# A change to a kernel

A Trainium2 kernel in raw Bass. Each change is traced through the code before it is run; then its result is given, and at the end why.

## The inputs

From the reference program:

~~~python
kernel_name = 'mk_xattn_ffn_d1_seqx_r8_5e5ba4'
~~~

The reference program's inputs, by name, type and shape:

~~~text
x: float32 [4, 256, 256]
ctx_512: float32 [4, 256, 64]
L0_xattn_Wq: float32 [64, 64]
L0_xattn_Wk: float32 [64, 64]
L0_xattn_gamma_raw: float32 []
L0_ffn_gate_w: float32 [256, 8]
L0_ffn_fc1_w: float32 [8, 256, 256]
L0_ffn_fc1_b: float32 [8, 256]
L0_ffn_fc2_w: float32 [8, 256, 256]
L0_ffn_fc2_b: float32 [8, 256]
L0_ffn_alpha: float32 [8]
~~~

## The kernel

This version passes the check below. Parts that the changes do not touch are left out, as marked.

~~~python
from contextlib import ExitStack
from math import erf, exp, pi
from concourse import mybir
P = 128
ALU = mybir.AluOpType
ACT = mybir.ActivationFunctionType
AX = mybir.AxisListType
F32 = mybir.dt.float32
# ... lines 9 to 22 stand in the diff
def normal_density(z):
    return exp(-z * z / 2) / (2 * pi) ** 0.5
def normal_quantile(share):
    low, high = -8.0, 8.0
    for _ in range(60):
        middle = (low + high) / 2
        if (1 + erf(middle / 2 ** 0.5)) / 2 < share:
            low = middle
        else:
            high = middle
    return low
def small_columns(experts, chunks):
    return [("gamma", 1), ("alpha", experts), ("gate_w", chunks * experts), ("b1", experts * chunks),
            ("identity", P), ("expert", experts), ("above", 8 * ROUNDS), ("split", 2)]
def xattn_moe_program(nc, x, attn, small, w, b2, out):
    HID = x.shape[2]
    D = attn.shape[0]
    TOKENS = attn.shape[1] - 2 * D
    EXPERTS = w.shape[1]
    N = HID
    BATCHES = TOKENS // N
    TILES = N // P
    CH = HID // P
    STEPS = BATCHES * EXPERTS
    SIM_SCALE = 1.0 / ((D // HEADS) ** 0.5 * HEADS)
    TOP_K = max(1, int(N * TOP_K_RATIO))
    ALL_ROUNDS = (TOP_K + 7) // 8
    LAST = (TOP_K - 1) % 8
    WINDOW = 8 * ROUNDS
    MIDDLE = TOP_K - (WINDOW + 1) / 2
    Z = normal_quantile(1 - (MIDDLE + 0.5) / N)
    SIGMA = (pi / 2) ** 0.5 / N ** 2
    PER_COUNT = DAMPING * SIGMA / (N * normal_density(Z))
    with ExitStack() as ctx:
        def sb(name, shape, dt=F32):
            return ctx.enter_context(nc.sbuf_tensor(name, shape, dt))
        def bank(name):
            return ctx.enter_context(nc.psum_tensor(name, [P, 512], F32))
        def sem(name):
            return ctx.enter_context(nc.semaphore(name))
        attn_sb = sb("attn_sb", [D, 2 * D + TOKENS])
        wq_sb, wk_sb, ctx_sb = attn_sb[:, 0:D], attn_sb[:, D:2 * D], attn_sb[:, 2 * D:]
        x_sb = sb("x_sb", [P, BATCHES, TILES, HID])
# ... lines 66 to 71 left out
        gamma_sb, alpha_sb, ident_sb, iota_sb, above_sb, split_sb = (
            cut[n] for n in ("gamma", "alpha", "identity", "expert", "above", "split"))
        gate_sb = cut["gate_w"].rearrange("p (c e) -> p c e", c=CH)
        b1_sb = cut["b1"].rearrange("p (e c) -> p e c", c=CH)
        w_sb = sb("w_sb", [P, EXPERTS, 2, CH, HID])
# ... lines 77 to 80 left out
        gate_parts = sb("gate_parts", [P, CH, 2, EXPERTS], F32R)
        w_hi = sb("w_hi", [P, EXPERTS, 2, CH, HID], F32R)
        w_lo = sb("w_lo", [P, EXPERTS, 2, CH, HID], F32R)
        m_sb = sb("m_sb", [D, D])
        u_sb = sb("u_sb", [D, TOKENS])
        sim = sb("sim", [P, BATCHES, TILES, N])
        act_waste = sb("act_waste", [P, TILES, N])
        row_sum = sb("row_sum", [P, BATCHES, TILES])
        spread = sb("spread", [P, BATCHES, TILES])
        neg_mean = sb("neg_mean", [P, TILES])
        neg_guess = sb("neg_guess", [P, BATCHES, TILES])
        signs = sb("signs", [P, BATCHES, TILES])
        off = sb("off", [P, TILES])
        guess = sb("guess", [P, TILES])
        above = sb("above", [P, TILES, N])
        count = sb("count", [P, TILES])
        few = sb("few", [P, TILES])
        missed = sb("missed", [P, TILES])
        ones = sb("ones", [P, 1])
        any_missed = sb("any_missed", [1, BATCHES])
        left = sb("left", [P, TILES, N])
        top = sb("top", [P, TILES, WINDOW])
        top8 = sb("top8", [P, TILES, 8])
        chosen = sb("chosen", [P, TILES, WINDOW])
        threshold = sb("threshold", [P, TILES])
        half = sb("half", [P, BATCHES, TILES, N])
# ... lines 107 to 121 stand in the diff
        xt_lo = sb("xt_lo", [P, 2, CH, N], F32R)
        logits = sb("logits", [P, TILES, EXPERTS])
        logits_t = sb("logits_t", [2 * EXPERTS, N])
        best = sb("best", [P, TILES, 8])
        best_at = sb("best_at", [P, TILES, 8], U32)
        best_f = sb("best_f", [P, TILES, 2])
        gap = sb("gap", [P, TILES])
        gap_th = sb("gap_th", [P, TILES])
        score = sb("score", [P, TILES, 2])
# ... lines 131 to 133 left out
        comb_hi = sb("comb_hi", [PARTS * EXPERTS, N], F32R)
        comb_parts = sb("comb_parts", [PARTS * EXPERTS, N], F32R)
        h_act = sb("h_act", [P, 2, CH, N])
        h_hi = sb("h_hi", [P, LAG + 1, CH, N], F32R)
        h_lo = sb("h_lo", [P, LAG + 1, CH, N], F32R)
        acc = sb("acc", [P, 2, TILES, HID])
        p_h = [bank("p_h0"), bank("p_h1")]
        p_y = [bank("p_y0"), bank("p_y1")]
        p_s = bank("p_s")
        p_a = bank("p_a")
        p_x = bank("p_x")
        def y_bank(s, t):
            return p_s if s == STEPS - 1 and t == 1 else p_y[s % 2]
        XT_BANKS = (p_x, p_a)
        p_g = bank("p_g")
        def tiled(b):
            return b[:, :].rearrange("p (t n) -> p t n", t=TILES)
        attn_in = sem("attn_in")
        ctx_in = sem("ctx_in")
        x_in = [sem("x_in0"), sem("x_in_rest")]
        small_in = sem("small_in")
        b2_in = sem("b2_in")
        w_in = [sem(f"w_in{e}") for e in range(EXPERTS)]
        out_done = [sem(f"out_done{b}") for b in range(BATCHES)]
        m_ready = sem("m_ready")
# ... lines 159 to 165 stand in the diff
        gam_th = sem("gam_th")
        gam_ready = sem("gam_ready")
        sig_th = sem("sig_th")
        sig_ready = sem("sig_ready")
        spread_ready = sem("spread_ready")
        mean_ready = sem("mean_ready")
        guess_ready = sem("guess_ready")
        signs_ready = sem("signs_ready")
        off_ready = sem("off_ready")
        counted = sem("counted")
        missed_ready = sem("missed_ready")
        missed_sum = sem("missed_sum")
        missed_known = sem("missed_known")
        search = sem("search")
        search_all = [sem(f"search_all{b}") for b in range(BATCHES)]
        chosen_ready = sem("chosen_ready")
        masked = sem("masked")
        masked_t = sem("masked_t")
        ln1_stats = sem("ln1_stats")
        ln1_agg = sem("ln1_agg")
# ... lines 186 to 192 stand in the diff
        base_sum = sem("base_sum")
# ... lines 194 to 200 stand in the diff
        xt_hi_ready = sem("xt_hi_ready")
        xt_lo_ready = sem("xt_lo_ready")
        gate_hi_ready = sem("gate_hi_ready")
        gate_lo_ready = sem("gate_lo_ready")
        logits_t_ready = sem("logits_t_ready")
        logits_t_copied = sem("logits_t_copied")
        logits_ready = sem("logits_ready")
        gating = sem("gating")
        gap_ready = sem("gap_ready")
# ... lines 210 to 217 left out
        const_set = sem("const_set")
        w_hi_early = sem("w_hi_early")
        w_hi_ready = sem("w_hi_ready")
        w_lo_ready = [[sem(f"w_lo_ready{e}_{j}") for j in range(2)] for e in range(EXPERTS)]
        h_ready = sem("h_ready")
        h_act_ready = sem("h_act_ready")
        h_hi_ready = sem("h_hi_ready")
        h_lo_ready = sem("h_lo_ready")
        h_lo_last = sem("h_lo_last")
        y_ready = sem("y_ready")
        y_added = sem("y_added")
        block = ctx.enter_context(nc.Block())
        COMB_T = p_g[0:PARTS * EXPERTS, 0:N]
# ... lines 231 to 237 stand in the diff
            if b == 0 and t:
                engine.wait_ge(sim0_copied, TILES - 1)
            else:
                engine.wait_ge(sim_copied, sim_count(b, t) if b else 1)
        @block.sync
# ... lines 243 to 252 stand in the diff
                    sp.dma_start(b2_sb[:], b2).then_inc(b2_in, 16)
                if e == 3:
                    sp.dma_start(x_sb[:, 1:].rearrange("p b t n -> p (b t) n"), x[:, TILES:]).then_inc(x_in[1], 16)
            for b in range(BATCHES - 1):
                sp.wait_ge(y_added, (b + 1) * EXPERTS)
                sp.dma_start(out[:, b * TILES:(b + 1) * TILES], acc[:, b % 2]).then_inc(out_done[b], 16)
            for t in range(TILES):
                b = BATCHES - 1
                sp.wait_ge(y_added, STEPS + t)
                sp.dma_start(out[:, b * TILES + t], acc[:, b % 2, t]).then_inc(out_done[b], 16)
            for b in range(BATCHES):
                sp.wait_ge(out_done[b], 16 if b < BATCHES - 1 else 16 * TILES)
        @block.tensor
        def _(pe):
            def u_of(b):
# ... lines 268 to 291 stand in the diff
                u_of(0)
                sim_of(0)
# ... lines 294 to 302 stand in the diff
                    pe.wait_ge(masked, b * TILES + r + 1)
                    for t in range(TILES):
                        last = nc.tensor.transpose(tiled(p_a)[:, t, r * P:(r + 1) * P],
                                                   half[:, b, r, t * P:(t + 1) * P], ident_sb)
                last.then_inc(masked_t, 1)
            def transpose_xn(b):
                pe.wait_ge(x1_ready, (b + 1) * TILES)
                if b:
                    pe.wait_ge(xt_lo_ready, b * CH)
                for t in range(TILES):
                    pe.wait_ge(xn_ready, b * TILES + t + 1)
# ... lines 314 to 318 left out
            def gate(b):
# ... lines 320 to 323 left out
                for n, (v, k) in enumerate((v, k) for v in (xt_hi, xt_lo) for k in range(CH)):
                    last = nc.tensor.matmul(LOGITS_T, gate_parts[:, k].rearrange("p j e -> p (j e)"),
# ... lines 326 to 338 left out
                                               comb[:, b, t].rearrange("p j e -> p (j e)"), ident_sb)
                last.then_inc(comb_tr, 1)
            def bias_sums(b):
                pe.wait_ge(comb_parts_ready, b + 1)
                if b == 0:
                    pe.wait_ge(b2_parts_ready, 1)
                else:
                    pe.wait_ge(b2_added, b)
                for t in range(TILES):
# ... lines 348 to 358 stand in the diff
                    pe.wait_ge(w_lo_ready[e][0], 1)
                if s >= 2:
                    pe.wait_ge(h_act_ready, s - 1)
                else:
                    pe.wait_ge(sim_copied, sim_count(BATCHES - 1, TILES - 1))
                trio = [(w_, xt_hi, k) for k in range(CH) for w_ in (w_hi, w_lo)]
                trio += [(w_hi, xt_lo, k) for k in range(CH)]
                for c in range(CH):
                    dst = tiled(p_h[s % 2])[:, c, :]
                    for n, (w_, v, k) in enumerate(trio):
                        if e == 0 and c == 0 and w_ is w_hi:
                            pe.wait_ge(xt_hi_ready if v is xt_hi else xt_lo_ready, b * CH + k + 1)
# ... lines 371 to 373 left out
            def down(s):
                b, e = divmod(s, EXPERTS)
                if b == 0:
                    pe.wait_ge(w_lo_ready[e][1], 1)
# ... lines 378 to 380 left out
                for t in range(TILES):
                    if s == STEPS - 1 and t == 1:
                        pe.wait_ge(b2_added, BATCHES)
                    dst = tiled(y_bank(s, t))[:, t, :]
                    trio = [(v, w_, k) for v, w_ in ((h_hi, w_hi), (h_hi, w_lo), (h_lo, w_hi)) for k in range(CH)]
                    for n, (v, w_, k) in enumerate(trio):
                        if t == 0 and v is h_lo and k == 0 and s < STEPS - 1:
                            pe.wait_ge(h_lo_ready, s + 1)
                        if t == 0 and v is h_lo and s == STEPS - 1:
                            pe.wait_ge(h_lo_last, k + 1)
                        last = nc.tensor.matmul(dst, v[:, s % (LAG + 1), k, t * P:(t + 1) * P], w_[:, e, 1, k, :],
                                                start=n == 0, stop=n == len(trio) - 1)
# ... lines 393 to 402 stand in the diff
                if more and e == 7:
                    transpose_xn(b + 1)
                if s < STEPS:
                    up(s)
                    if e == 0:
                        gate(b)
                    if e == 1:
                        turn_logits(b)
                    if e == 4:
# ... lines 412 to 414 left out
                if more and e == 2:
                    sum_missed(b + 1)
# ... lines 417 to 421 left out
        def _(act):
            def u_copy(b):
                act.wait_ge(u_ready, b + 1)
                nc.scalar.activation(u_sb[:, b * N:(b + 1) * N], U_BANKS[b][0:D, 0:N], ACT.Copy,
                                     scale=SIM_SCALE).then_inc(u_copied, 1)
            def sim_copy(b):
                for t in range(TILES if b else 1):
                    act.wait_ge(sim_ready, (b + 1) * TILES if b else 1)
                    nc.scalar.activation(sim[:, b, t], tiled(SIM_BANKS[b][t])[:, t, :], ACT.Copy,
                                         accum_out=row_sum[:, b, t:t + 1]).then_inc(sim_copied, 1)
            def spread_of(b):
                for t in range(TILES):
                    wait_for_sim(act, b, t)
                    nc.scalar.activation(act_waste[:, t], sim[:, b, t], ACT.Abs, scale=-float(N),
                                         bias=row_sum[:, b, t:t + 1],
                                         accum_out=spread[:, b, t:t + 1]).then_inc(spread_ready, 1)
            def signs_of(b):
                for t in range(TILES):
                    act.wait_ge(guess_ready, b * TILES + t + 1)
                    nc.scalar.activation(act_waste[:, t], sim[:, b, t], ACT.Sign, bias=neg_guess[:, b, t:t + 1],
                                         accum_out=signs[:, b, t:t + 1]).then_inc(signs_ready, 1)
            def sigmoid(b):
                nc.scalar.activation(half[:, b], sim[:, b], ACT.Tanh, scale=0.5).then_inc(sig_th, 1)
# ... lines 445 to 447 left out
                nc.scalar.activation(half[:, b], half[:, b], ACT.Identity, scale=gam[:, 1:2],
                                     bias=gam[:, 1:2]).then_inc(sig_ready, 1)
            def weight_hi(e):
                act.wait_ge(w_in[e], 16)
                nc.scalar.activation(w_hi[:, e], w_sb[:, e], ACT.Copy).then_inc(w_hi_ready, 1)
            def xt_hi_of(b):
                if b >= 2:
                    act.wait_ge(h_ready, (b - 1) * EXPERTS)
                for k in range(CH):
                    act.wait_ge(xn_t, b * CH + k + 1)
                    nc.scalar.activation(xt_hi[:, b % 2, k], XT_BANKS[k][:, 0:N], ACT.Copy).then_inc(xt_hi_ready, 1)
            def gelu(s):
# ... lines 460 to 463 left out
                for c in range(CH):
                    last = nc.scalar.activation(h_act[:, s % 2, c], tiled(p_h[s % 2])[:, c, :], ACT.Gelu,
                                                bias=b1_sb[:, e, c:c + 1])
                last.then_inc(h_act_ready, 1)
            def hidden_hi(s):
                act.wait_ge(h_act_ready, s + 1)
                if s > LAG:
                    act.wait_ge(y_ready, s - LAG)
                nc.scalar.activation(h_hi[:, s % (LAG + 1)], h_act[:, s % 2], ACT.Copy).then_inc(h_hi_ready, 1)
            def comb_hi_of(b):
                act.wait_ge(comb_tr, b + 1)
                nc.scalar.activation(comb_hi[:], COMB_T, ACT.Copy).then_inc(comb_hi_ready, 1)
            nc.scalar.preload_act_table(ACT.Gelu)
# ... lines 477 to 502 stand in the diff
                more = b + 1 < BATCHES
                if e == 7 and more:
                    xt_hi_of(b + 1)
                gelu(s)
                if e == 0:
# ... lines 508 to 513 stand in the diff
                if e == 2 and more:
                    sigmoid(b + 1)
                if e == 4:
                    comb_hi_of(b)
                if e == 5 and b + 2 < BATCHES:
                    spread_of(b + 2)
                if e == 7 and b + 2 < BATCHES:
# ... lines 521 to 534 stand in the diff
            def base(b):
                pool.wait_ge(ln1_mul, b + 1)
                for t in range(TILES):
                    last = nc.gpsimd.tensor_scalar(x_sb[:, b, t], x_sb[:, b, t], mul1[:, b, t:t + 1],
                                                   add1[:, b, t:t + 1], ALU.mult, ALU.add)
                last.then_inc(base_ready, 1)
            def add_masked(b):
                pool.wait_ge(masked, (b + 1) * TILES)
                pool.wait_ge(base_ready, b + 1)
                nc.gpsimd.tensor_tensor(x_sb[:, b], x_sb[:, b], half[:, b], ALU.add).then_inc(base_sum, 1)
            def hidden_lo(s):
                pool.wait_ge(h_hi_ready, s + 1)
                if s > LAG:
# ... lines 548 to 595 stand in the diff
                    dve.wait_ge(y_ready, s - LAG)
# ... lines 597 to 604 stand in the diff
                nc.vector.scalar_tensor_tensor(add1[:, b, :], mv1[:, b, :, 0], gam[:, 3:4], rstd1[:, b, :], ALU.mult,
                                               ALU.mult).then_inc(ln1_mul, 1)
            def gamma_terms():
                dve.wait_ge(gam_th, 1)
                nc.vector.tensor_scalar(gam[:, 1:2], gam[:, 0:1], 0.125, 0.125, ALU.mult, ALU.add)
# ... lines 610 to 626 stand in the diff
                                        accum_out=row_sum[:, 0, t:t + 1]).then_inc(sim0_copied, 1)
            def mean(b, t):
                wait_for_sim(dve, b, t)
                nc.vector.tensor_scalar(neg_mean[:, t:t + 1], row_sum[:, b, t:t + 1], -1.0 / N, None,
                                        ALU.mult).then_inc(mean_ready, 1)
# ... lines 632 to 672 stand in the diff
                    tile_before()
                    step_of_tile(nc.vector.max(top[:, t, 8 * r:8 * r + 8], left[:, t]))
            def drop_eight(r):
                for t in range(TILES):
                    tile_before()
                    step_of_tile(nc.vector.match_replace(left[:, t], top[:, t, 8 * r:8 * r + 8], left[:, t], REPLACED))
            def choose(b):
                for t in range(TILES):
                    dve.wait_ge(search, steps[0] - TILES + 1 + t)
                    nc.vector.scalar_tensor_tensor(chosen[:, t], above_sb, count[:, t:t + 1], top[:, t, :],
                                                   ALU.is_equal, ALU.mult,
                                                   accum_out=threshold[:, t:t + 1]).then_inc(chosen_ready, 1)
            def know_missed(b):
                dve.wait_ge(missed_sum, b + 1)
                nc.vector.tensor_reduce(any_missed[:, b:b + 1], p_a[0:1, 0:TILES], AX.X, ALU.add).then_inc(
                    missed_known, 1)
            def search_everything(b):
                dve.wait_ge(search, steps[0])
                n = 0
                for r in range(ALL_ROUNDS):
                    last_round = r == ALL_ROUNDS - 1
                    for t in range(TILES):
                        if n >= TILES:
                            dve.wait_ge(search_all[b], n - TILES + 1)
                        nc.vector.max(top[:, t, 0:8] if last_round else top8[:, t],
                                      left[:, t] if r else sim[:, b, t]).then_inc(search_all[b], 1)
                        n += 1
                    for t in range(TILES):
                        if last_round:
                            nc.vector.memset(count[:, t:t + 1], TOP_K - 1 - LAST).then_inc(search_all[b], 1)
                        else:
                            dve.wait_ge(search_all[b], n - TILES + 1)
                            nc.vector.match_replace(left[:, t], top8[:, t], left[:, t] if r else sim[:, b, t],
                                                    REPLACED).then_inc(search_all[b], 1)
                        n += 1
                dve.wait_ge(search_all[b], n)
            def search_again_if_missed(b):
                dve.wait_ge(missed_known, b + 1)
                rows = nc.vector.value_load(any_missed[0:1, b:b + 1].bitcast(I32))
                with nc.vector.If(rows > 0):
                    search_everything(b)
            def mask(b):
# ... lines 715 to 721 stand in the diff
                for t in range(TILES):
                    dve.wait_ge(masked, b * TILES + t + 1)
                    last = nc.vector.tensor_tensor(x_sb[:, b, t], x_sb[:, b, t], half[:, b, t], ALU.add)
                last.then_inc(base_sum, 1)
            def residual(b):
                dve.wait_ge(masked_t, b + 1)
                dve.wait_ge(base_sum, b + 1)
# ... lines 729 to 735 stand in the diff
                    dve.wait_ge(xn_t, b * CH)
                for t in range(TILES):
                    nc.vector.tensor_scalar(xn[:, t], x1[:, b, t], mv2[:, b, t, 0:1], rstd2[:, b, t:t + 1],
                                            ALU.subtract, ALU.mult).then_inc(xn_ready, 1)
            def xt_lo_of(b):
                for k in range(CH):
                    dve.wait_ge(xt_hi_ready, b * CH + k + 1)
                    nc.vector.tensor_tensor(xt_lo[:, b % 2, k], XT_BANKS[k][:, 0:N], xt_hi[:, b % 2, k],
                                            ALU.subtract).then_inc(xt_lo_ready, 1)
# ... lines 745 to 750 left out
            def top2(b):
                dve.wait_ge(logits_ready, b + 1)
                step(nc.vector.tensor_reduce(logits[:], LOGIT_PARTS.rearrange("p t j e -> p t e j"), AX.X, ALU.add))
# ... lines 754 to 757 left out
                nc.vector.tensor_tensor(gap[:], best[:, :, 0], best[:, :, 1], ALU.subtract).then_inc(gap_ready, 1)
# ... lines 759 to 762 left out
            def combine(b):
# ... lines 764 to 769 left out
                step(nc.vector.tensor_scalar(score[:, :, 0], gap_th[:], 0.5, 0.5, ALU.mult, ALU.add))
                step(nc.vector.tensor_scalar(score[:, :, 1], gap_th[:], -0.5, 0.5, ALU.mult, ALU.add))
                settle()
                step(nc.vector.tensor_tensor(picked[:], picked[:], score[:].unsqueeze(3).to_broadcast(by_rank),
                                             ALU.mult))
                settle()
                step(nc.vector.tensor_tensor(weight[:], picked[:, :, 0], picked[:, :, 1], ALU.add))
                settle()
                nc.vector.tensor_tensor(comb[:, b], weight[:].unsqueeze(2).to_broadcast(by_part),
                                        alpha_sb.unsqueeze(1).unsqueeze(1).to_broadcast(by_part),
                                        ALU.mult).then_inc(comb_ready, 1)
                dve.wait_ge(comb_ready, b + 1)
            def comb_parts_of(b):
# ... lines 783 to 785 left out
                nc.vector.scalar_tensor_tensor(comb_parts[:], comb_hi[:], split_sb[0:PARTS * EXPERTS, 0:1], COMB_T,
                                               ALU.mult, ALU.add).then_inc(comb_parts_ready, 1)
            def b2_parts_of():
                dve.wait_ge(b2_hi_ready, 1)
                nc.vector.scalar_tensor_tensor(b2_parts[:], b2_hi[:], split_sb[0:PARTS * EXPERTS, 1:2], b2_sb[:],
                                               ALU.mult, ALU.add).then_inc(b2_parts_ready, 1)
            def add_biases(b):
                dve.wait_ge(b2_ready, b + 1)
                dve.wait_ge(y_added, b * EXPERTS + B2_AFTER + 1)
                nc.vector.tensor_tensor(acc[:, b % 2], acc[:, b % 2], tiled(p_s), ALU.add).then_inc(b2_added, 1)
            def add_expert(s):
# ... lines 797 to 804 left out
                for t in range(TILES):
                    if s == STEPS - 1:
                        dve.wait_ge(y_ready, s + 1 + t)
                    so_far = acc[:, b % 2, t] if e else x1[:, b, t]
                    last = nc.vector.scalar_tensor_tensor(acc[:, b % 2, t], tiled(y_bank(s, t))[:, t, :],
                                                          comb[:, b, t, 0, e:e + 1], so_far, ALU.mult, ALU.add)
                    if t == TILES - 1 or s == STEPS - 1:
                        last.then_inc(y_added, 1)
            def guesses(b):
                for t in range(TILES):
# ... lines 815 to 839 stand in the diff
            know_missed(0)
            drop_eight(1)
            search_again_if_missed(0)
            take_eight(2)
            choose(0)
            mask(0)
            add_masked(0)
            residual(0)
            normalise(0)
            guesses(1)
            xt_lo_of(0)
            ln1(1)
            b2_parts_of()
            weight_lo(DVE_SPLITS[0])
            for s in range(STEPS + LAG):
# ... lines 855 to 871 left out
                if more and e == 2:
                    take_eight(1)
                    know_missed(nxt)
                    ln1_affine(nxt)
# ... lines 876 to 881 left out
                if s == 4:
                    weight_lo(DVE_SPLITS[1])
# ... lines 884 to 891 left out
                if e == EXPERTS - 1 and nxt + 1 < BATCHES:
                    guesses(nxt + 1)
                    ln1(nxt + 1)
# ... lines 895 to 900 left out
def kernel(x, ctx_512, L0_xattn_Wq, L0_xattn_Wk, L0_xattn_gamma_raw, L0_ffn_gate_w, L0_ffn_fc1_w, L0_ffn_fc1_b,
# ... lines 902 to 909 left out
    def rows(w):
# ... lines 911 to 914 left out
    parts = {
# ... lines 916 to 922 left out
        "above": repeated(max(1, int(S * TOP_K_RATIO)) - 1 - np.arange(8 * ROUNDS)),
    }
    arrays = {
        "x": np.asarray(x).reshape(T, P, H).transpose(1, 0, 2),
        "attn": np.concatenate([np.asarray(L0_xattn_Wq), np.asarray(L0_xattn_Wk),
                                np.asarray(ctx_512).reshape(B * S, -1).T], axis=1),
        "small": np.concatenate([parts[name] for name, _ in small_columns(E, C)], axis=1),
        "w": np.stack([rows(L0_ffn_fc1_w), rows(L0_ffn_fc2_w)], axis=2),
# ... lines 931 to 940 left out
~~~

## The check

Each version is built for the chip and then run in the instruction-level simulator with its race detector on. The run must end, and the outputs must be finite and agree with the reference within bounds. A version can fail by a data race, a semaphore race, a deadlock, NaN or inf, wrong values, a read of memory that it has not written, or a refusal by the build. The simulator fills memory that was never written with NaN and refuses most reads of bytes that still belong to an earlier tile.

## Change 1, to the kernel above

~~~diff
--- before.py
+++ after.py
@@ -9,14 +9,17 @@
 F32R = mybir.dt.float32r
 U32 = mybir.dt.uint32
 I32 = mybir.dt.int32
+BF16 = mybir.dt.bfloat16
 TOP_K_RATIO = 0.3
 HEADS = 4
 LN_EPS = 1e-5
 REPLACED = -3.0e38
 ROUNDS = 3
 DAMPING = 0.8
-EARLY = 1
-BEFORE_LN2 = 4
+POOL_HI = 2
+WARM_FIRST = 9
+WARM_BEFORE_MASK = 14
+WARM_BEFORE_XN = 18
 DVE_SPLITS = (6, 7)
 B2_AFTER = 4
 LAG = 2
@@ -107,15 +110,13 @@
         gam = sb("gam", [P, 4])
         stats = sb("stats", [P, TILES, 6])
         mv1 = sb("mv1", [P, BATCHES, TILES, 2])
-        veps1 = sb("veps1", [P, BATCHES, TILES])
         rstd1 = sb("rstd1", [P, BATCHES, TILES])
         mul1 = sb("mul1", [P, BATCHES, TILES])
         add1 = sb("add1", [P, BATCHES, TILES])
         stats2 = sb("stats2", [P, TILES, 6])
         mv2 = sb("mv2", [P, BATCHES, TILES, 2])
-        veps2 = sb("veps2", [P, BATCHES, TILES])
         rstd2 = sb("rstd2", [P, BATCHES, TILES])
-        neg_half = sb("neg_half", [P, TILES])
+        warm = sb("warm", [P, N], BF16)
         x1 = sb("x1", [P, BATCHES, TILES, HID])
         xn = sb("xn", [P, TILES, HID])
         xt_hi = sb("xt_hi", [P, 2, CH, N], F32R)
@@ -159,7 +160,7 @@
         m_copied = sem("m_copied")
         u_ready = sem("u_ready")
         u_copied = sem("u_copied")
-        u_mid_copied = sem("u_mid_copied")
+        warm_set = sem("warm_set")
         sim_ready = sem("sim_ready")
         sim_copied = sem("sim_copied")
         sim0_copied = sem("sim0_copied")
@@ -186,7 +187,6 @@
         better_ready = sem("better_ready")
         few_ready = sem("few_ready")
         b2_added = sem("b2_added")
-        ln1_veps = sem("ln1_veps")
         ln1_rstd = sem("ln1_rstd")
         ln1_mul = sem("ln1_mul")
         base_ready = sem("base_ready")
@@ -194,7 +194,6 @@
         x1_ready = sem("x1_ready")
         ln2_stats = sem("ln2_stats")
         ln2_agg = sem("ln2_agg")
-        ln2_veps = sem("ln2_veps")
         ln2_rstd = sem("ln2_rstd")
         xn_ready = sem("xn_ready")
         xn_t = sem("xn_t")
@@ -231,7 +230,7 @@
         LOGITS_T = p_g[0:2 * EXPERTS, 0:N]
         LOGIT_PARTS = p_g[:, N:N + TILES * 2 * EXPERTS].rearrange("p (t j e) -> p t j e", t=TILES, j=2)
         U_BANKS = (p_a, p_x, p_y[0], p_y[1])
-        SIM_BANKS = ((p_s, p_h[0]), (p_h[1],) * TILES, (p_g,) * TILES, (p_s,) * TILES)
+        SIM_BANKS = ((p_s, p_h[0]), (p_h[1],) * TILES, (p_g,) * TILES, (p_y[0],) * TILES)
         def sim_count(b, t):
             return 1 + (b - 1) * TILES + t + 1
         def wait_for_sim(engine, b, t):
@@ -243,10 +242,10 @@
         def _(sp):
             first = 2 * D + N
             sp.dma_start(attn_sb[:, 0:first], attn[:, 0:first]).then_inc(attn_in, 16)
+            sp.dma_start(x_sb[:, 0], x[:, 0:TILES]).then_inc(x_in[0], 16)
+            sp.dma_start(attn_sb[:, first:], attn[:, first:]).then_inc(ctx_in, 16)
             sp.dma_start(small_sb[:], small).then_inc(small_in, 16)
-            sp.dma_start(x_sb[:, 0], x[:, 0:TILES]).then_inc(x_in[0], 16)
             sp.dma_start(w_sb[:, 0], w[:, 0]).then_inc(w_in[0], 16)
-            sp.dma_start(attn_sb[:, first:], attn[:, first:]).then_inc(ctx_in, 16)
             for e in range(1, EXPERTS):
                 sp.dma_start(w_sb[:, e], w[:, e]).then_inc(w_in[e], 16)
                 if e == 1:
@@ -268,24 +267,24 @@
                 nc.tensor.matmul(U_BANKS[b][0:D, 0:N], m_sb[:], ctx_sb[:, b * N:(b + 1) * N], start=True,
                                  stop=True).then_inc(u_ready, 1)
             def sim_of(b):
-                if b in (0, BATCHES - 1):
-                    pe.wait_ge(u_copied, 1 if b == 0 else 2)
-                else:
-                    pe.wait_ge(u_mid_copied, b)
-                if b == BATCHES - 1:
-                    pe.wait_ge(sim_copied, 1)
+                pe.wait_ge(u_copied, b + 1)
                 for t in range(TILES):
                     n0 = b * N + t * P
                     nc.tensor.matmul(tiled(SIM_BANKS[b][t])[:, t, :], u_sb[:, n0:n0 + P],
                                      ctx_sb[:, b * N:(b + 1) * N], start=True, stop=True).then_inc(sim_ready, 1)
             def sum_missed(b):
-                pe.wait_ge(missed_ready, b + 1)
+                pe.wait_ge(missed_ready, (b + 1) * TILES)
                 if b == 0:
                     pe.wait_ge(u_copied, 1)
                 else:
                     pe.wait_ge(xt_lo_ready, b * CH)
                 nc.tensor.matmul(p_a[0:1, 0:TILES], ones[:], missed[:], start=True, stop=True).then_inc(missed_sum, 1)
+            def keep_warm(products):
+                for _ in range(products):
+                    nc.tensor.matmul(p_y[1][:, 0:N], warm[:, 0:P], warm[:], start=True, stop=True)
             def similarities():
+                pe.wait_ge(warm_set, 1)
+                keep_warm(WARM_FIRST)
                 pe.wait_ge(attn_in, 16)
                 nc.tensor.matmul(p_g[0:D, 0:D], wq_sb, wk_sb, start=True, stop=True).then_inc(m_ready, 1)
                 pe.wait_ge(m_copied, 1)
@@ -294,9 +293,9 @@
                 pe.wait_ge(ctx_in, 16)
                 for b in range(1, BATCHES):
                     u_of(b)
-                for b in range(1, BATCHES):
-                    if b == BATCHES - 1:
-                        sum_missed(0)
+                sim_of(1)
+                sum_missed(0)
+                for b in range(2, BATCHES):
                     sim_of(b)
             def transpose_masked(b):
                 for r in range(TILES):
@@ -348,11 +347,6 @@
                     last = nc.tensor.matmul(tiled(p_s)[:, t, :], comb_parts[:, t * P:(t + 1) * P], b2_parts[:],
                                             start=True, stop=True)
                 last.then_inc(b2_ready, 1)
-            def keep_busy(products):
-                pe.wait_ge(w_lo_ready[0][0], 1)
-                pe.wait_ge(u_copied, 2)
-                for _ in range(products):
-                    nc.tensor.matmul(p_y[1][:, 0:N], w_hi[:, 0, 0, 0, 0:P], w_hi[:, 0, 0, 0, :], start=True, stop=True)
             def up(s):
                 b, e = divmod(s, EXPERTS)
                 if b == 0:
@@ -393,10 +387,12 @@
                     if t == TILES - 1 or s == STEPS - 1:
                         last.then_inc(y_ready, 1)
             similarities()
+            pe.wait_ge(u_copied, BATCHES)
+            keep_warm(WARM_BEFORE_MASK)
             transpose_masked(0)
-            keep_busy(12)
+            keep_warm(WARM_BEFORE_XN)
             transpose_xn(0)
-            keep_busy(3)
+            keep_warm(3)
             for s in range(STEPS + LAG):
                 b, e = divmod(s, EXPERTS)
                 more = b + 1 < BATCHES
@@ -477,26 +473,24 @@
             act.wait_ge(m_ready, 1)
             nc.scalar.activation(m_sb[:], p_g[0:D, 0:D], ACT.Copy).then_inc(m_copied, 1)
             u_copy(0)
-            act.wait_ge(small_in, 16)
-            nc.scalar.activation(gam[:, 0:1], gamma_sb, ACT.Tanh, scale=0.5).then_inc(gam_th, 1)
             sim_copy(0)
             spread_of(0)
             signs_of(0)
-            u_copy(BATCHES - 1)
-            weight_hi(EARLY)
+            act.wait_ge(small_in, 16)
+            nc.scalar.activation(gam[:, 0:1], gamma_sb, ACT.Tanh, scale=0.5).then_inc(gam_th, 1)
+            for b in range(1, BATCHES):
+                u_copy(b)
             sigmoid(0)
-            weight_hi(EARLY + 1)
-            nc.scalar.activation(gate_parts[:, :, 0], gate_sb, ACT.Copy).then_inc(gate_hi_ready, 1)
+            weight_hi(POOL_HI)
             for b in range(1, BATCHES):
                 sim_copy(b)
-                weight_hi(EARLY + 1 + b)
-            weight_hi(EARLY + BATCHES + 1)
+            nc.scalar.activation(gate_parts[:, :, 0], gate_sb, ACT.Copy).then_inc(gate_hi_ready, 1)
+            weight_hi(POOL_HI + 1)
             spread_of(1)
             act.wait_ge(b2_in, 16)
             nc.scalar.activation(b2_hi[:], b2_sb[:], ACT.Copy).then_inc(b2_hi_ready, 1)
             xt_hi_of(0)
-            for e in range(EARLY + BATCHES + 2, EXPERTS):
-                weight_hi(e)
+            weight_hi(POOL_HI + 2)
             signs_of(1)
             for s in range(STEPS):
                 b, e = divmod(s, EXPERTS)
@@ -508,6 +502,8 @@
                     act.wait_ge(logits_t_ready, b + 1)
                     nc.scalar.activation(logits_t[:], LOGITS_T, ACT.Copy).then_inc(logits_t_copied, 1)
                 hidden_hi(s)
+                if POOL_HI + 3 + s < EXPERTS:
+                    weight_hi(POOL_HI + 3 + s)
                 if e == 1:
                     act.wait_ge(gap_ready, b + 1)
                     nc.scalar.activation(gap_th[:], gap[:], ACT.Tanh, scale=0.5).then_inc(gap_th_ready, 1)
@@ -521,14 +517,17 @@
                     signs_of(b + 2)
         @block.gpsimd
         def _(pool):
-            def rstd(veps, rs, b, veps_ready, ready):
-                pool.wait_ge(veps_ready, b + 1)
-                nc.gpsimd.tensor_tensor(rs[:, b, :], veps[:, b, :], neg_half[:], ALU.pow).then_inc(ready, 1)
+            def rstd(mv, rs, b, agg_ready, ready):
+                pool.wait_ge(agg_ready, (b + 1) * TILES)
+                nc.gpsimd.tensor_scalar(rs[:, b, :], mv[:, b, :, 1], LN_EPS, -0.5, ALU.add, ALU.pow).then_inc(ready, 1)
+            def weight_hi(e):
+                pool.wait_ge(w_in[e], 16)
+                nc.gpsimd.tensor_copy(w_hi[:, e], w_sb[:, e]).then_inc(w_hi_early, 1)
             def weight_lo(e, matrices=(0, 1)):
-                if e < EARLY:
+                if e < POOL_HI:
                     pool.wait_ge(w_hi_early, e + 1)
                 else:
-                    pool.wait_ge(w_hi_ready, e - EARLY + 1)
+                    pool.wait_ge(w_hi_ready, e - POOL_HI + 1)
                 for j in matrices:
                     nc.gpsimd.tensor_tensor(w_lo[:, e, j], w_sb[:, e, j], w_hi[:, e, j],
                                             ALU.subtract).then_inc(w_lo_ready[e][j], 1)
@@ -548,48 +547,55 @@
                     pool.wait_ge(y_ready, s - LAG)
                 nc.gpsimd.tensor_tensor(h_lo[:, s % (LAG + 1)], h_act[:, s % 2], h_hi[:, s % (LAG + 1)],
                                         ALU.subtract).then_inc(h_lo_ready, 1)
-            nc.gpsimd.memset(neg_half[:], -0.5).then_inc(const_set, 1)
             nc.gpsimd.memset(ones[:], 1.0).then_inc(const_set, 1)
-            pool.wait_ge(const_set, 2)
-            rstd(veps1, rstd1, 0, ln1_veps, ln1_rstd)
+            weight_hi(0)
+            rstd(mv1, rstd1, 0, ln1_agg, ln1_rstd)
+            weight_lo(0)
             base(0)
-            for e in range(BEFORE_LN2):
-                weight_lo(e)
+            weight_hi(1)
+            weight_lo(1)
             pool.wait_ge(gate_hi_ready, 1)
             nc.gpsimd.tensor_tensor(gate_parts[:, :, 1], gate_sb, gate_parts[:, :, 0], ALU.subtract).then_inc(
                 gate_lo_ready, 1)
-            rstd(veps2, rstd2, 0, ln2_veps, ln2_rstd)
-            for e in range(BEFORE_LN2, DVE_SPLITS[0]):
-                weight_lo(e)
+            pool.wait_ge(base_sum, 1)
+            weight_lo(2, matrices=(0,))
+            rstd(mv2, rstd2, 0, ln2_agg, ln2_rstd)
+            pool.wait_ge(xn_ready, TILES)
+            weight_lo(2, matrices=(1,))
+            weight_lo(3)
             for s in range(STEPS):
                 b, e = divmod(s, EXPERTS)
                 more = b + 1 < BATCHES
                 if s < STEPS - 1:
                     hidden_lo(s)
+                if s < 2:
+                    weight_lo(4 + s)
                 if more and e == 0:
-                    rstd(veps1, rstd1, b + 1, ln1_veps, ln1_rstd)
+                    rstd(mv1, rstd1, b + 1, ln1_agg, ln1_rstd)
                 if more and e == 2:
                     base(b + 1)
                 if more and e == 3:
                     add_masked(b + 1)
                 if more and e == 5:
-                    rstd(veps2, rstd2, b + 1, ln2_veps, ln2_rstd)
+                    rstd(mv2, rstd2, b + 1, ln2_agg, ln2_rstd)
                 if s == 5:
                     weight_lo(DVE_SPLITS[0], matrices=(1,))
                 if s == 7:
                     weight_lo(DVE_SPLITS[1], matrices=(1,))
         @block.vector
         def _(dve):
-            def moments(rows, stats_, mv, veps, stats_ready, agg_ready, veps_ready, b, rows_ready=None):
-                for t in range(TILES):
-                    if rows_ready is not None:
-                        dve.wait_ge(rows_ready, b * TILES + t + 1)
-                    nc.vector.bn_stats(stats_[:, t, :], rows[:, b, t]).then_inc(stats_ready, 1)
-                for t in range(TILES):
-                    dve.wait_ge(stats_ready, b * TILES + t + 1)
-                    nc.vector.bn_aggr(mv[:, b, t, :], stats_[:, t, :]).then_inc(agg_ready, 1)
-                dve.wait_ge(agg_ready, (b + 1) * TILES)
-                nc.vector.tensor_scalar(veps[:, b, :], mv[:, b, :, 1], LN_EPS, None, ALU.add).then_inc(veps_ready, 1)
+            def ln1_moments(b, t):
+                dve.wait_ge(x_in[min(b, 1)], 16)
+                nc.vector.bn_stats(stats[:, t, :], x_sb[:, b, t]).then_inc(ln1_stats, 1)
+            def ln2_moments(b, t):
+                dve.wait_ge(x1_ready, b * TILES + t + 1)
+                nc.vector.bn_stats(stats2[:, t, :], x1[:, b, t]).then_inc(ln2_stats, 1)
+            def ln1_gather(b, t):
+                dve.wait_ge(ln1_stats, b * TILES + t + 1)
+                nc.vector.bn_aggr(mv1[:, b, t, :], stats[:, t, :]).then_inc(ln1_agg, 1)
+            def ln2_gather(b, t):
+                dve.wait_ge(ln2_stats, b * TILES + t + 1)
+                nc.vector.bn_aggr(mv2[:, b, t, :], stats2[:, t, :]).then_inc(ln2_agg, 1)
             def hidden_lo(s):
                 for k in range(CH):
                     dve.wait_ge(h_hi_ready, s + 1)
@@ -597,8 +603,10 @@
                     nc.vector.tensor_tensor(h_lo[:, s % (LAG + 1), k], h_act[:, s % 2, k], h_hi[:, s % (LAG + 1), k],
                                             ALU.subtract).then_inc(h_lo_last, 1)
             def ln1(b):
-                dve.wait_ge(x_in[min(b, 1)], 16)
-                moments(x_sb, stats, mv1, veps1, ln1_stats, ln1_agg, ln1_veps, b)
+                for t in range(TILES):
+                    ln1_moments(b, t)
+                for t in range(TILES):
+                    ln1_gather(b, t)
             def ln1_affine(b):
                 dve.wait_ge(ln1_rstd, b + 1)
                 nc.vector.tensor_scalar(mul1[:, b, :], rstd1[:, b, :], gam[:, 2:3], 1.0, ALU.mult, ALU.add)
@@ -610,17 +618,10 @@
                 nc.vector.tensor_scalar(gam[:, 2:3], gam[:, 0:1], -0.5, 0.5, ALU.mult, ALU.add)
                 nc.vector.tensor_scalar(gam[:, 3:4], gam[:, 0:1], 0.5, -0.5, ALU.mult, ALU.add).then_inc(gam_ready, 1)
                 dve.wait_ge(gam_ready, 1)
-            def weight_hi(e):
-                dve.wait_ge(w_in[e], 16)
-                nc.vector.tensor_copy(w_hi[:, e], w_sb[:, e]).then_inc(w_hi_early, 1)
             def weight_lo(e):
-                dve.wait_ge(w_hi_ready, e - EARLY + 1)
+                dve.wait_ge(w_hi_ready, e - POOL_HI + 1)
                 nc.vector.tensor_tensor(w_lo[:, e, 0], w_sb[:, e, 0], w_hi[:, e, 0],
                                         ALU.subtract).then_inc(w_lo_ready[e][0], 1)
-            def u_copy(b):
-                dve.wait_ge(u_ready, b + 1)
-                nc.vector.tensor_scalar(u_sb[:, b * N:(b + 1) * N], U_BANKS[b][0:D, 0:N], SIM_SCALE, None,
-                                        ALU.mult).then_inc(u_mid_copied, 1)
             def sim_copy(t):
                 dve.wait_ge(sim_ready, t + 1)
                 nc.vector.tensor_scalar(sim[:, 0, t], tiled(SIM_BANKS[0][t])[:, t, :], 1.0, None, ALU.mult, ALU.add,
@@ -632,41 +633,46 @@
             def first_guess(b, t):
                 dve.wait_ge(mean_ready, b * TILES + t + 1)
                 dve.wait_ge(spread_ready, b * TILES + t + 1)
-                nc.vector.scalar_tensor_tensor(neg_guess[:, b, t:t + 1], spread[:, b, t:t + 1], -Z * SIGMA,
-                                               neg_mean[:, t:t + 1], ALU.mult, ALU.add).then_inc(guess_ready, 1)
+                nc.vector.tensor_scalar(neg_guess[:, b, t:t + 1], spread[:, b, t:t + 1], -Z * SIGMA,
+                                        neg_mean[:, t:t + 1], ALU.mult, ALU.add).then_inc(guess_ready, 1)
             def better_guess(b, t):
                 dve.wait_ge(signs_ready, b * TILES + t + 1)
-                nc.vector.scalar_tensor_tensor(off[:, t:t + 1], signs[:, b, t:t + 1], N - 2 * MIDDLE,
-                                               spread[:, b, t:t + 1], ALU.add, ALU.mult).then_inc(off_ready, 1)
+                nc.vector.tensor_scalar(off[:, t:t + 1], signs[:, b, t:t + 1], N - 2 * MIDDLE,
+                                        spread[:, b, t:t + 1], ALU.add, ALU.mult).then_inc(off_ready, 1)
                 dve.wait_ge(off_ready, b * TILES + t + 1)
-                nc.vector.scalar_tensor_tensor(guess[:, t:t + 1], off[:, t:t + 1], PER_COUNT / 2,
-                                               neg_guess[:, b, t:t + 1], ALU.mult,
-                                               ALU.subtract).then_inc(better_ready, 1)
+                nc.vector.tensor_scalar(guess[:, t:t + 1], off[:, t:t + 1], PER_COUNT / 2,
+                                        neg_guess[:, b, t:t + 1], ALU.mult,
+                                        ALU.subtract).then_inc(better_ready, 1)
             def count_above(b, t):
                 dve.wait_ge(better_ready, b * TILES + t + 1)
                 nc.vector.tensor_scalar(above[:, t], sim[:, b, t], guess[:, t:t + 1], None, ALU.is_ge, ALU.add,
                                         accum_out=count[:, t:t + 1]).then_inc(counted, 1)
             def flag_few(b):
-                dve.wait_ge(counted, (b + 1) * TILES)
-                nc.vector.tensor_scalar(few[:], count[:], TOP_K - WINDOW, None, ALU.is_lt).then_inc(few_ready, 1)
+                for t in range(TILES):
+                    dve.wait_ge(counted, b * TILES + t + 1)
+                    nc.vector.tensor_scalar(few[:, t:t + 1], count[:, t:t + 1], TOP_K - WINDOW, None,
+                                            ALU.is_lt).then_inc(few_ready, 1)
             def flag_missed(b):
-                dve.wait_ge(few_ready, b + 1)
                 if b:
                     dve.wait_ge(missed_sum, b)
-                nc.vector.scalar_tensor_tensor(missed[:], count[:], TOP_K, few[:], ALU.is_ge, ALU.add).then_inc(
-                    missed_ready, 1)
+                for t in range(TILES):
+                    dve.wait_ge(few_ready, b * TILES + t + 1)
+                    nc.vector.tensor_scalar(missed[:, t:t + 1], count[:, t:t + 1], TOP_K, few[:, t:t + 1],
+                                            ALU.is_ge, ALU.add).then_inc(missed_ready, 1)
             steps = [0]
             def step_of_tile(ins):
                 steps[0] += 1
                 ins.then_inc(search, 1)
             def tile_before():
                 dve.wait_ge(search, steps[0] - TILES + 1)
+            def sim_of_tile(b, t):
+                return sim[:, b, t] if b else tiled(SIM_BANKS[0][t])[:, t, :]
             def drop_above(b):
                 for t in range(TILES):
                     dve.wait_ge(counted, b * TILES + t + 1)
                     if t == TILES - 1:
                         flag_missed(b)
-                    step_of_tile(nc.vector.scalar_tensor_tensor(left[:, t], above[:, t], REPLACED, sim[:, b, t],
+                    step_of_tile(nc.vector.scalar_tensor_tensor(left[:, t], above[:, t], REPLACED, sim_of_tile(b, t),
                                                                 ALU.mult, ALU.add))
             def take_eight(r):
                 for t in range(TILES):
@@ -715,7 +721,7 @@
                 dve.wait_ge(sig_ready, b + 1)
                 for t in range(TILES):
                     dve.wait_ge(chosen_ready, b * TILES + t + 1)
-                    nc.vector.scalar_tensor_tensor(half[:, b, t], sim[:, b, t], threshold[:, t:t + 1],
+                    nc.vector.scalar_tensor_tensor(half[:, b, t], sim_of_tile(b, t), threshold[:, t:t + 1],
                                                    half[:, b, t], ALU.is_ge, ALU.mult).then_inc(masked, 1)
             def add_masked(b):
                 dve.wait_ge(base_ready, b + 1)
@@ -729,7 +735,10 @@
                 for t in range(TILES):
                     nc.vector.tensor_tensor(x1[:, b, t], x_sb[:, b, t], tiled(p_a)[:, t, :], ALU.add).then_inc(
                         x1_ready, 1)
-                moments(x1, stats2, mv2, veps2, ln2_stats, ln2_agg, ln2_veps, b, x1_ready)
+                for t in range(TILES):
+                    ln2_moments(b, t)
+                for t in range(TILES):
+                    ln2_gather(b, t)
             def normalise(b):
                 dve.wait_ge(ln2_rstd, b + 1)
                 if b:
@@ -815,25 +824,23 @@
                     mean(b, t)
                 for t in range(TILES):
                     first_guess(b, t)
-            ln1(0)
-            gamma_terms()
-            ln1_affine(0)
-            for e in range(EARLY):
-                weight_hi(e)
-            mean(0, 0)
+            nc.vector.memset(warm[:], 1.0).then_inc(warm_set, 1)
             for t in range(1, TILES):
                 sim_copy(t)
+            for t in range(TILES):
                 mean(0, t)
-            first_guess(0, 0)
-            u_copy(1)
-            for t in range(1, TILES):
+            for t in range(TILES):
+                ln1_moments(0, t)
                 first_guess(0, t)
-            u_copy(2)
+            for t in range(TILES):
+                ln1_gather(0, t)
             for t in range(TILES):
                 better_guess(0, t)
                 count_above(0, t)
             flag_few(0)
+            gamma_terms()
             drop_above(0)
+            ln1_affine(0)
             take_eight(0)
             drop_eight(0)
             take_eight(1)
~~~

### Trace

1. Hunks in order.
- Constants: `EARLY` and `BEFORE_LN2` go; `POOL_HI = 2` and the `WARM_*` counts come in.
- Buffers: `veps1`, `veps2`, `neg_half` go; `warm` (bf16, [P, N]) is added.
- Semaphores: `u_mid_copied`, `ln1_veps`, `ln2_veps` go; `warm_set` is added.
- `SIM_BANKS[3]` moves from `p_s` to `p_y[0]`. The SP loads are reordered.
- PE: `sim_of` waits on `u_copied`; `sum_missed` waits `(b + 1) * TILES`; `keep_warm` writes `p_y[1]`; `sum_missed(0)` moves earlier.
- ACT: takes all `u_copy` calls; `weight_hi` covers experts 2 to 7, with 5, 6, 7 inside the loop.
- Pool: `rstd` uses `tensor_scalar`; `weight_hi(0)` and `weight_hi(1)` come in; the `neg_half` memset and `pool.wait_ge(const_set, 2)` are removed.
- DVE: moments split per tile; small guess operations become `tensor_scalar`; flags per tile; batch 0 similarities are read from PSUM; `gamma_terms` and `ln1_affine(0)` move later.

2. Does `keep_warm` collide in `p_y[1]`? The first 9 products precede `u_of(3)` on the same PE queue, and matmuls complete in program order. The next 14 follow `pe.wait_ge(u_copied, BATCHES)`, so ACT has finished reading `p_y[1]`. Operand `warm` is ordered by `warm_set`. The bank is clean.

3. Does `p_y[0]` as the batch 3 similarity bank collide? `u_of(2)` writes it, and `sim_of(3)` waits `u_copied` 4, past `u_copy(2)`. The next writer, `down(0)`, follows `up(0)`, which waits `sim_copied` at `sim_count(3, 1)` = 1 + 4 + 1 + 1 = 7 with TILES = 2. ACT supplies 1 + 3*2 = 7.

4. DVE now reads `p_s` and `p_h[0]` in `drop_above(0)` and `mask(0)`. Could PE overwrite them first? `up(0)` writes `p_h[0]` and `bias_sums(0)` writes `p_s`, both after `transpose_masked(0)`, which waits `masked` 1 and 2. With batch 3 moved off `p_s`, no other early writer exists. ACT's only read of `p_s` is `sim_copy(0)`; DVE has waited `sim_copied` in `mean(0, 0)`. Each DVE instruction has one PSUM tensor input, the allowed number.

5. The `tensor_scalar` rewrites keep the arithmetic: `spread * (-Z * SIGMA) + neg_mean`, `(signs + c) * spread`, `off * PER_COUNT / 2 - neg_guess`, `(count >= TOP_K) + few`. The pointer scalars are fp32 [P, 1]. `few_ready` and `missed_ready` now rise twice a batch, and the waits `b * TILES + t + 1` and `(b + 1) * TILES` match.

6. Could the late ACT `weight_hi` deadlock? DVE `weight_lo(6)`, before its loop, waits `w_hi_ready` 6 - 2 + 1 = 5: experts 2, 3, 4, 5, 6. Expert 6 is cast on ACT at s = 1, after `hidden_hi(1)` and before `act.wait_ge(gap_ready, b + 1)`. The printed part of that path to `hidden_hi(1)` needs `up(0)`, `up(1)` and `gate(0)`, not DVE work behind `weight_lo(6)`. Pool `weight_lo(5)` at s = 1 needs count 4, given at s = 0. DVE `weight_lo(7)` at s = 4 needs 6, given at s = 2. No cycle appears; unprinted lines of `gelu` are not judged.

7. Pool's early order: `weight_hi(0)`, `rstd` on `ln1_agg` 2, `weight_lo(0)`, `base(0)` on `ln1_mul` 1. DVE reaches `ln1_affine(0)` after `drop_above(0)`, with no need of `base(0)`. Later `pool.wait_ge(base_sum, 1)` is met by DVE `add_masked(0)`, whose `base_ready` came from `base(0)`. Pool's read of its own `w_hi` is fenced by `w_hi_early`. This order progresses.

8. The removed Pool block took `pool.wait_ge(const_set, 2)` with it. That wait covered `neg_half` and `ones`. Who reads `ones`? PE: `nc.tensor.matmul(p_a[0:1, 0:TILES], ones[:], missed[:], ...)`. The writer is Pool: `nc.gpsimd.memset(ones[:], 1.0).then_inc(const_set, 1)`. Which edge orders them now? No printed wait on `const_set` remains.

9. In the earlier version the edge was indirect: memset, `const_set` wait on Pool, `rstd` raising `ln1_rstd`, DVE `ln1_affine(0)` waiting on it ahead of `drop_above(0)`, then `missed_ready` to PE. Now `flag_missed(0)` is called inside `drop_above(0)`, and `ln1_affine(0)` stands after it.

10. Is there another Pool edge before `sum_missed(0)`? PE's waits up to there: `warm_set` (DVE), `attn_in`, `m_copied` (ACT), `u_copied` (ACT), `ctx_in`, `missed_ready` (DVE). DVE's waits up to `flag_missed(0)`: `sim_ready`, `sim_copied`, `sim0_copied`, `mean_ready`, `x_in[0]`, `spread_ready`, `ln1_stats`, `signs_ready`, `off_ready`, `better_ready`, `counted`, `gam_th`, `gam_ready`, `few_ready`. They come from PE, ACT, DVE itself or a DMA. ACT's waits up to the gamma Tanh: `m_ready`, `u_ready`, `sim_ready`, the similarity copies, `guess_ready`, `small_in`. None has Pool as a source.

11. So Pool's write of `ones` and PE's read have no ordering path. The Trainium skill's architecture overview says engines run in parallel and synchronize only through semaphores. The memset is Pool's first instruction and would in practice land early, so the values would likely be right; the missing edge is nevertheless there on every schedule. `sum_missed(1)` and later are ordered through Pool's later work.

12. Remaining: `rstd`'s strided view `mv[:, b, :, 1]` has TILES elements matching `rs[:, b, :]`, and `(var + LN_EPS)` to the power -0.5 is the former result. `ident_sb` on PE stays behind `small_in` through ACT, `gam_th` and DVE's `masked`. Neither adds a fault.

13. The weighing: the arithmetic, bank moves and printed counts hold. The one fault is the unordered pair on `ones`: with the `const_set` wait gone and `ln1_affine(0)` moved behind `flag_missed(0)`, nothing makes PE wait for Pool. The race detector should report a data race on `ones` at `sum_missed(0)`; an uninitialised read would need an unusually late memset and ranks below it.

Verdict before the run: it fails with a data race (chance of passing: 7 in 100).

### Result

The version was refused by the build.

~~~text
AssertionError: tensor_scalar on nc.gpsimd: op0=add and op1=pow must each be one of bypass, add, subtract, mult, max, min, is_equal, is_gt, is_ge, is_le, is_lt, the Pool engine's TENSOR_SCALAR op set (neuron-cc: NCC_IXCG966 "Instruction engine check failed (Pool)"; a bit-vector op pair is a Vector-engine-only form there, NCC_IBIR766). not_equal and the bit-vector ops run on nc.vector.tensor_scalar; divide, pow, mod and abs_max on neither engine's tensor_scalar
  line 945, in kernel: xattn_moe_program(nc, out=out, **aps)
  line 518, in xattn_moe_program: @block.gpsimd
  line 552, in _: rstd(mv1, rstd1, 0, ln1_agg, ln1_rstd)
  line 522, in rstd: nc.gpsimd.tensor_scalar(rs[:, b, :], mv[:, b, :, 1], LN_EPS, -0.5, ALU.add, ALU.pow).then_inc(ready, 1)
~~~

## Trying a fix

The build refuses `rstd(mv1, rstd1, 0, ln1_agg, ln1_rstd)`: its Pool `tensor_scalar` pairs `ALU.add` with `ALU.pow`, and `pow` is outside the listed Pool set. The change fused DVE's former epsilon addition with Pool's former `tensor_tensor` power. The `mv2` calls share the helper; `base` uses only mult and add. A repair can keep Pool reading the variance directly, add epsilon there, wait for that result, then raise it by `neg_half` with the formerly accepted `tensor_tensor`. This keeps DVE free of the addition. Step 11 also found `ones` unordered between Pool and PE: `ln1_affine(0)` now follows `flag_missed(0)`. A `const_set` wait in `sum_missed` supplies that edge without moving DVE work back.

~~~diff
--- before.py
+++ after.py
@@ -117,4 +117,5 @@
         mv2 = sb("mv2", [P, BATCHES, TILES, 2])
         rstd2 = sb("rstd2", [P, BATCHES, TILES])
+        neg_half = sb("neg_half", [P, TILES])
         warm = sb("warm", [P, N], BF16)
         x1 = sb("x1", [P, BATCHES, TILES, HID])
@@ -162,4 +163,5 @@
         u_copied = sem("u_copied")
         warm_set = sem("warm_set")
+        eps_added = sem("eps_added")
         sim_ready = sem("sim_ready")
         sim_copied = sem("sim_copied")
@@ -274,4 +276,5 @@
                                      ctx_sb[:, b * N:(b + 1) * N], start=True, stop=True).then_inc(sim_ready, 1)
             def sum_missed(b):
+                pe.wait_ge(const_set, 2)
                 pe.wait_ge(missed_ready, (b + 1) * TILES)
                 if b == 0:
@@ -518,7 +521,11 @@
         @block.gpsimd
         def _(pool):
+            eps_count = [0]
             def rstd(mv, rs, b, agg_ready, ready):
                 pool.wait_ge(agg_ready, (b + 1) * TILES)
-                nc.gpsimd.tensor_scalar(rs[:, b, :], mv[:, b, :, 1], LN_EPS, -0.5, ALU.add, ALU.pow).then_inc(ready, 1)
+                nc.gpsimd.tensor_scalar(rs[:, b, :], mv[:, b, :, 1], LN_EPS, None, ALU.add).then_inc(eps_added, 1)
+                eps_count[0] += 1
+                pool.wait_ge(eps_added, eps_count[0])
+                nc.gpsimd.tensor_tensor(rs[:, b, :], rs[:, b, :], neg_half[:], ALU.pow).then_inc(ready, 1)
             def weight_hi(e):
                 pool.wait_ge(w_in[e], 16)
@@ -548,5 +555,7 @@
                 nc.gpsimd.tensor_tensor(h_lo[:, s % (LAG + 1)], h_act[:, s % 2], h_hi[:, s % (LAG + 1)],
                                         ALU.subtract).then_inc(h_lo_ready, 1)
+            nc.gpsimd.memset(neg_half[:], -0.5).then_inc(const_set, 1)
             nc.gpsimd.memset(ones[:], 1.0).then_inc(const_set, 1)
+            pool.wait_ge(const_set, 2)
             weight_hi(0)
             rstd(mv1, rstd1, 0, ln1_agg, ln1_rstd)
~~~

The addition uses an allowed operation, and the power returns to the accepted form. `eps_added` rises once per `rstd` call, and Pool waits for each rise before the in-place power; DVE still sees one rise of each ready semaphore. `const_set` reaches 2 before Pool uses `neg_half` or PE reads `ones`. The added buffer is TILES values wide. The chief risk is a second fault in the DVE block, which the refused build had not reached. Chance of passing: 80 in 100.

The patched version passed the check.

The run confirms that the patched version builds and passes; it was not run on a chip. The patch cures the refusal and keeps DVE's epsilon addition removed. It gives up the single Pool instruction: addition, wait and power now follow one another. Adding epsilon on DVE, as the starting kernel did, was another place. No run tested the `const_set` wait on PE alone, so the need for it remains a reading of the code.

## Why change 1 failed

The rule that decides the case comes from the message: both ops of a Pool `tensor_scalar` must belong to that form's own set, whatever Pool accepts in another form. The starting kernel stayed within it by adding epsilon on DVE and giving Pool only a `tensor_tensor` power, with the exponent held in a tile.

On a chip. The build refuses this version, so no program exists and nothing reaches a chip.

The trace in hindsight. Step 12 went wrong. It cleared `rstd` on shape and arithmetic, and did not check that an op legal in `tensor_tensor` is legal as `op1` of a Pool `tensor_scalar`. The removed lines gave the hint: the starting kernel spent a DVE add, a `veps` buffer and a whole `neg_half` tile to reach `pow` through `tensor_tensor`, although `LN_EPS` and -0.5 are plain constants.

Step 13 then rested the forecast on run-time order, while a build refusal comes before any run. Its claim that the unordered pair on `ones` is the one fault was false.

The second fault, named in steps 8 to 11, follows from the printed waits: no edge led from the `ones` memset to `sum_missed(0)`. It was never seen in a run, since the build stopped first. The patched version closes it with `pe.wait_ge(const_set, 2)`.

To carry over. When a change moves an ALU op to another instruction form or another engine, such as `ALU.pow` from Pool's `tensor_tensor` to its `tensor_scalar`, check that the op is allowed in that form on that engine before checking the arithmetic. Moving this `tensor_scalar` to `nc.vector` would not have helped, since the message allows `pow` on neither engine's `tensor_scalar`. Helper buffers that look redundant in the old code are a reason to ask whether the shorter form is legal.
